# A change to a kernel

A Trainium2 kernel in raw Bass. Each change is traced through the code before it is run; then its result is given, and at the end why.

## The inputs

From the reference program:

~~~python
kernel_name = 'mk_perceiver_d1_seqx_r2_ac9f15'
~~~

The reference program's inputs, by name, type and shape:

~~~text
x: float32 [1, 256, 2048]
ctx_4096: float32 [1, 25088, 2048]
L0_attn_Wq: float32 [2048, 64, 32]
L0_attn_bq: float32 [64, 32]
L0_attn_Wk: float32 [2048, 64, 8]
L0_attn_bk: float32 [64, 8]
L0_attn_Wv: float32 [2048, 64, 8]
L0_attn_bv: float32 [64, 8]
L0_ffn_W_base: float32 [2048, 2048]
L0_ffn_b_base: float32 [2048]
L0_ffn_W_gate: float32 [8, 2048]
L0_ffn_A: float32 [8, 16, 2048]
L0_ffn_B: float32 [8, 2048, 16]
~~~

## The kernel

This version passes the check below. Parts that the changes do not touch are left out, as marked.

~~~python
from contextlib import ExitStack
import concourse.bass as bass
from concourse import mybir
F32 = mybir.dt.float32
U32 = mybir.dt.uint32
ALU = mybir.AluOpType
ACT = mybir.ActivationFunctionType
AX = mybir.AxisListType
F32R = mybir.dt.float32r
BF16 = mybir.dt.bfloat16
P = 128
BANK = 512
# ... lines 13 to 23 left out
def perceiver_block(nc, x, ctx, wq, bq, wk, bk, wv, bv, w_base, b_base, w_gate, lora_a, lora_b, out):
    _, TOK, DIM = x.shape
# ... lines 26 to 29 left out
    EXPERTS, RANK, _ = lora_a.shape
    OUTF = w_base.shape[0]
    TT = TOK // P
    DC = DIM // P
    KB = 512
# ... lines 35 to 38 left out
    ER = EXPERTS * RANK
    AG = ER + EXPERTS
    SCALE = 1.0 / float(DH) ** 0.5
    FB = OUTF // KB
    OCT = P // 8
    SQ = 32
    QR = P // SQ
    QF = DIM // QR
    RG = KB // SQ
    HALF = QF // 2
    CH = DC // 2
# ... lines 50 to 84 left out
    with ExitStack() as stack:
# ... lines 86 to 121 left out
        win = put(at_probs + 12 * KIB, "win", [P, P // SQ, DIM // QR])
# ... lines 123 to 126 left out
        b_nat = put(at_b, "b_nat", [P, DC, ER])
        quads = put(at_b, "quads", [P, TT, QR, P])
# ... lines 129 to 139 left out
        iota8 = sb("iota8", [P, EXPERTS])
# ... lines 141 to 201 left out
        gate_e = late("gate_e", [P, TT, EXPERTS])
        gate_s = late("gate_s", [P, TT])
        gate_r = late("gate_r", [P, TT])
        gate_p = late("gate_p", [P, TT, EXPERTS])
# ... lines 206 to 210 left out
        pick = late("pick", [P, TT, 2, EXPERTS])
        route = late("route", [P, TT, EXPERTS])
# ... lines 213 to 223 left out
        lg = late("lg", [P, TT, EXPERTS])
# ... lines 225 to 234 left out
        x_loaded = [[sem(f"x_loaded{t}_{half}") for half in range(2)] for t in range(TT)]
# ... lines 236 to 264 left out
        probs_moved = [sem(f"probs_moved{q}") for q in range(TT)]
# ... lines 266 to 269 left out
        acc_updated = sem("acc_updated")
# ... lines 271 to 290 left out
        b_loaded = sem("b_loaded")
# ... lines 292 to 294 left out
        att_shifted = sem("att_shifted")
        att_exped = sem("att_exped")
        att_out = sem("att_out")
        att_recip = sem("att_recip")
        att_normed = sem("att_normed")
        att_back = sem("att_back")
        a_summed = sem("a_summed")
        base_first = sem("base_first")
        base_kept = [sem(f"base_kept{t}") for t in range(TT)]
        o_kept = sem("o_kept")
        oc_ready = sem("oc_ready")
        router_kept = sem("router_kept")
        x1b_ready = sem("x1b_ready")
        x1_summed = sem("x1_summed")
        router_done = sem("router_done")
        gate_max = sem("gate_max")
        gate_exped = sem("gate_exped")
        hw_ready = sem("hw_ready")
        hwt_done = sem("hwt_done")
        hwt_ready = sem("hwt_ready")
        base_done = sem("base_done")
        y_ready = sem("y_ready")
        stored = sem("stored")
        x_dram = x[0].rearrange("(t p) d -> p t d", p=P)
        out_dram = out[0].rearrange("(t p) d -> p t d", p=P)
        wk_rows = wk.rearrange("(a c i) d h -> a i c (d h)", a=QR, i=SQ)
        wv_rows = wv.rearrange("(a c i) d h -> a i c (d h)", a=QR, i=SQ)
        wq_rows = wq_dram.rearrange("(a c i) n -> a i c n", a=QR, i=SQ)
        def w_hi(w):
            return (more_hi if w >= MORE_W and w // RING_CH % 2 else ch_hi)[:, w % RING_CH, :]
        def w_lo(w):
            return (more_lo if w >= MORE_W and w // RING_CH % 2 else ch_lo)[:, w % RING_CH, :]
        class Turn:
            def __init__(self, i, step, off=0):
                self.i, self.step, self.off, self.parity = i, step, off, (1 + step) % 2
                self.first = isinstance(i, int) and i < 0
# ... lines 331 to 337 stand in the diff
                return self.i * (2 * n) + n * (2 * self.off + 1 + self.step) + plus
        def x0_part(part, k):
            return part[:, k // TT * 4:k // TT * 4 + 4, k % TT * P:(k % TT + 1) * P]
        def piece_of(v, by_tiles):
            return (v % PIECES, v // PIECES) if by_tiles else (v // TT, v % TT)
        def out_bank(v, by_tiles):
            return END_BANKS[v] if by_tiles else OUT_BANK + v % 2
        FIRST = Turn(-1, 1)
        START = (Turn(0, 0), Turn(0, 1))
        PAIRS = (NB - 3) // 2
        WQ_PAIRS = DC // 2
        LAST_M = PAIRS - WQ_PAIRS
        assert LAST_M == OUTF // P - 1
        REST = (Turn(PAIRS, 0), Turn(PAIRS, 1))
        PIECE_AFTER = {6: 0, 8: 1, 9: 2, 11: 3, 13: 4, 15: 5}
        LATE_AFTER = {0: 6, 1: 7}
        SECOND_PIECE_AFTER = {7: 0, 8: 1, 9: 2, 11: 3, 13: 4, 15: 5}
        def in_pairs(eng, work):
            with eng.Fori(1, WQ_PAIRS) as i:
                for step in range(2):
                    work(Turn(i, step))
        def in_w_pairs(eng, work):
            with eng.Fori(0, PAIRS - WQ_PAIRS) as m:
                for step in range(2):
                    work(Turn(m, step, WQ_PAIRS), m)
        block = stack.enter_context(nc.Block())
        @block.sync
        def _(sp):
            def load_rows(j, src):
                sp.dma_start(raw[:, j % 2], src).then_inc(raw_loaded[j], 16)
            def ctx_rows(row0, j):
                return ctx[0, bass.ds(row0, KB), j * BANK:(j + 1) * BANK].rearrange("(t p) d -> p t d", p=P)
            def load_quarters(h, src, to=quart, done=quart_loaded):
                for a in range(QR):
                    sp.dma_start(to[a * SQ:(a + 1) * SQ, h], src(a)).then_inc(done[h], 16)
            def ctx_quarter(row0, h):
                return lambda a: ctx[0, bass.ds(row0, KB), a * QF + h * HALF:a * QF + (h + 1) * HALF].rearrange(
                    "(r j) x -> j r x", j=SQ)
            def load_in_chunks(to, src, a, done):
                sp.dma_start(to.rearrange("p (c a i) -> p a c i", a=QR, i=SQ)[:, a],
                             src[:, a * QF:(a + 1) * QF].rearrange("p (c i) -> p c i", i=SQ)).then_inc(done, 16)
            def load_win(m):
                for a in range(QR):
# ... lines 381 to 390 left out
            for t in range(TT):
                for half in range(2):
                    cols = slice(half * DIM // 2, (half + 1) * DIM // 2)
                    sp.dma_start(x_in[:, t, cols], x_dram[:, t, cols]).then_inc(x_loaded[t][half], 16)
# ... lines 395 to 397 left out
            for j in range(2):
                load_rows(j, ctx_rows(0, j))
            load_quarters(1, ctx_quarter(KB, 1))
            for j in range(2):
                sp.wait_ge(nat_ready[j], 1)
                load_rows(j + 2, ctx_rows(0, j + 2))
            def next_quarters(turn, h, src):
                sp.wait_ge(chunk_transposed, turn.times(DC, CH * (h + 1)))
                load_quarters(h, src)
            def move_next_probs(turn, q):
                sp.wait_ge(probs_ready, turn.times(TT, q + 1))
                for b in range(QR):
                    sp.dma_start(quads[b * SQ:(b + 1) * SQ, q], probs[:, q, b * P:(b + 1) * P]).then_inc(probs_moved[q], 16)
            def next_block(turn, m=None):
                step = turn.step if m is not None else None
                quarter = ctx_quarter
                next_quarters(turn, 0, quarter(turn.times(KB, KB), 0))
                if step == 1:
                    store_turned(m, 3)
                for j in range(2):
                    sp.wait_ge(nat_ready[j + 2], turn.times(1))
                    load_rows(j, ctx_rows(turn.times(KB), j))
                if step == 0:
                    store_turned(m, 0)
                if step == 1:
                    store_turned(m, 4)
                next_quarters(turn, 1, quarter(turn.times(KB, KB), 1))
                if step == 0:
                    store_turned(m, 1)
                for j in range(2):
                    if j == 1 and step == 1:
                        sp.wait_ge(wt_stored[4], m * 16 + 16)
                    sp.wait_ge(nat_ready[j], turn.times(1, 1))
                    load_rows(j + 2, ctx_rows(turn.times(KB), j + 2))
                    if j == 0 and step == 1:
                        sp.wait_ge(wt_stored[3], m * 16 + 16)
# ... lines 434 to 451 stand in the diff
            last_row0 = REST[1].times(KB)
            sp.wait_ge(chunk_transposed, DC * (NB - 1) + CH)
            store_turned(LAST_M, 3)
            for j in range(2):
                sp.wait_ge(nat_ready[j + 2], NB - 1)
# ... lines 457 to 464 stand in the diff
                             b_.rearrange("(a d) h -> a (d h)", a=1)).then_inc(bias_loaded, 16)
            load_w_rows(0, wk_rows)
            sp.wait_ge(nat_ready[0], NB)
            load_rows(2, ctx_rows(last_row0, 2))
            store_turned(LAST_M, 4)
            sp.wait_ge(nat_ready[1], NB)
            load_rows(3, ctx_rows(last_row0, 3))
            for k in range(5):
                sp.wait_ge(wt_stored[k], 16 * (LAST_M + 1))
            load_w_rows(1, wk_rows)
            for j in range(2, PIECES):
                sp.wait_ge(nat_ready[j], NB)
                load_w_rows(j, wk_rows)
            sp.dma_start(side_rows[32:32 + REP, 0:QKC],
                         bq.rearrange("d (g j) -> j (d g)", j=REP), allow_slow_non_contiguous=True).then_inc(bias_loaded, 16)
            for a in range(QR):
                load_in_chunks(side_rows[64:64 + EXPERTS, :], w_gate, a, gate_loaded)
            for n, rows in ((1, wq_rows), (2, wv_rows)):
                for j in range(PIECES):
                    sp.wait_ge(nat_ready[j], NB + n)
                    load_w_rows(j, rows)
            def store_qk(n, w, of):
                for t in range(TT):
                    sp.wait_ge(qk_split, TT * n + t + 1)
                    for at, slots in STACK_RUNS[w]:
                        sp.dma_start(qk_dram[w, t, at:at + slots.stop - slots.start].rearrange("s g m d -> m (s g) d"),
                                     of[:, t, slots].rearrange("p s (g d) -> p (s g) d", d=DH)).then_inc(qk_stored, 16)
            def heads_back(w, to):
                sp.wait_ge(qk_stored, 3 * TT * (2 - w) * 16)
                for m in range(0, P, SLICE):
                    for t in range(TT):
                        at = P // TT * t
                        sp.dma_start(to[at:at + STACK, m:m + SLICE],
                                     qk_dram[w, t, :, :, m:m + SLICE].rearrange("s g m d -> (s g) m d")).then_inc(qk_back, 16)
            store_qk(0, 1, k_nat)
            sp.wait_ge(nat_ready[0], NB + 3)
            for a in range(QR):
# ... lines 502 to 516 left out
        def _(pool):
            pool.memset(ident[:, :], 0.0).then_inc(consts_set, 1)
            pool.memset(ones[:, :], 1.0).then_inc(consts_set, 1)
            pool.iota(iota8[:, :], [[1, EXPERTS]], base=0, channel_multiplier=0,
# ... lines 521 to 527 left out
            for t in range(TT):
                pool.memset(acc[:, t, :], 0.0).then_inc(acc_updated, 1)
# ... lines 530 to 540 left out
            with pool.Fori(0, WQ_PAIRS) as i:
                for step in range(2):
                    pool.dma_start(wq_in[:], wq[bass.ds(i * (2 * P) + step * P, P)].rearrange("p d h -> p (d h)")
                                   ).then_inc(wq_loaded, 16)
                    split_block(Turn(i, step), range(2))
                    pool.wait_ge(wq_loaded, i * 32 + 16 * step + 16)
                    pool.tensor_tensor(w4[:, :, 0], w4[:, :, 0], w4[:, :, 1], ALU.add).then_inc(wq_half, 1)
                    pool.tensor_tensor(w4[:, :, 2], w4[:, :, 2], w4[:, :, 3], ALU.add).then_inc(wq_half, 1)
                    pool.wait_ge(wq_half, i * 4 + 2 * step + 2)
                    pool.tensor_tensor(wq_out[:], w4[:, :, 0], w4[:, :, 2], ALU.add).then_inc(wq_summed, 1)
                    pool.wait_ge(wq_summed, i * 2 + step + 1)
                    pool.dma_start(wq_dram[bass.ds(i * (2 * P) + step * P, P)], wq_out[:]).then_inc(wq_stored, 16)
                    pool.wait_ge(wq_stored, i * 32 + 16 * step + 16)
                    split_block(Turn(i, step), range(2, PIECES))
# ... lines 555 to 562 left out
            def w_pair(turn, m):
                if turn.step == 1:
# ... lines 565 to 594 left out
            def sums(src, out, rows, before):
                quads = src[rows].rearrange("p (n j) -> p n j", j=REP)
                first, second = half_sum[0][rows], half_sum[1][rows]
                pool.tensor_tensor(first, quads[:, :, 0], quads[:, :, 1], ALU.add).then_inc(a_summed, 1)
                pool.tensor_tensor(second, quads[:, :, 2], quads[:, :, 3], ALU.add).then_inc(a_summed, 1)
                pool.wait_ge(a_summed, before + 2)
                for c in range(PC):
                    cols = slice(c * P, (c + 1) * P)
                    to = out[rows, cols].rearrange("p (a b g) -> p b a g", a=QR, b=PC)
                    pool.tensor_tensor(to, first[:, cols].rearrange("p (b a g) -> p b a g", a=QR, b=PC),
                                       second[:, cols].rearrange("p (b a g) -> p b a g", a=QR, b=PC),
                                       ALU.add).then_inc(a_summed, 1)
                pool.wait_ge(a_summed, before + 2 + PC)
            pool.wait_ge(gate_loaded, 16 * QR)
            sums(side_rows, gate_sum, slice(64, 64 + EXPERTS), 0)
            pool.wait_ge(a_loaded, 16 * QR)
            sums(a_nat, a_sum, slice(0, P), 2 + PC)
# ... lines 612 to 620 left out
            def add_bias(piece):
                t, cols = piece // FB, slice(piece % FB * KB, (piece % FB + 1) * KB)
# ... lines 623 to 625 left out
                pool.tensor_tensor(x2_b[:, t, cols], acc[:, t, cols], b_base_all[:, cols], ALU.add).then_inc(x1b_ready, 1)
# ... lines 627 to 633 left out
        def _(act):
# ... lines 635 to 646 left out
            def hi_chunk(number, c):
                act.wait_ge(chunk_transposed, number + 1)
                if not isinstance(number, int) or number >= RING_CH:
# ... lines 650 to 659 left out
            def softmax(turn, q):
# ... lines 661 to 663 left out
                if turn.by_dma:
                    to = to.rearrange("p (b t j) -> p t b j", b=QR, t=KT)
                    of = of.rearrange("p (t b j) -> p t b j", b=QR, t=KT)
# ... lines 667 to 671 left out
            def probs_group(turn, q):
                if turn.by_dma:
# ... lines 674 to 677 left out
            def row_piece(turn, j):
                hi_piece(j, turn.times(16, 16), turn.times(8, 2 * j + 2 - 8), None if turn.first else out_ready)
            def late_row_piece(turn, j):
                hi_piece(j, turn.times(16), turn.times(8, 2 * j + 2 - 16), None if turn.second else out_ready)
# ... lines 682 to 684 left out
            def iteration(turn):
                late = {} if turn.first else {8: 2, 11: 3} if turn.second else {LEAD: 2, 7: 3}
                for c in range(LEAD, DC if turn.last else DC + LEAD):
                    hi_chunk(turn.times(DC, c), c)
                    if c == LEAD and not turn.first:
                        for q in range(TT):
                            softmax(turn, q)
                    if c == (7 if turn.second else 5) and not turn.first:
# ... lines 693 to 696 left out
                    rows = FIRST_ROWS if turn.first else SECOND_ROWS if turn.second else ROWS
# ... lines 698 to 779 left out
            def v_group(k):
                t, half = k // 2, k % 2
                act.wait_ge(plain_done, H_V + k + 1)
                for j in range(2):
                    rows, col = slice(DH * j, DH * (j + 1)), (KVH + 1) * j + 4 * half
# ... lines 785 to 795 left out
            for w in range(RING_CH, PRE_W + RING_CH):
# ... lines 797 to 801 left out
                if k == GATE_AFTER:
                    hi_group(G_GATE, G_GATE, ag_hi[:, :, ER:AG],
                             ps[:, MID_BANK + G_GATE % 2, 0:DC * EXPERTS].rearrange("p (c n) -> p c n", c=DC))
# ... lines 805 to 807 left out
                if k == GSUM_AFTER:
                    hi_group(G_GSUM, G_GSUM, sum_hi[:, :, ER:AG],
                             ps[:, MID_BANK + G_GSUM % 2, 0:PC * EXPERTS].rearrange("p (c n) -> p c n", c=PC))
# ... lines 811 to 834 left out
            for half in range(2):
                act.wait_ge(att_back, half + 1)
                for t in range(TT):
                    act.activation(o_nat[:, t].rearrange("p (d g) -> p g d", g=KVH)[:, 4 * half:4 * half + 4, :],
                                   ps[:, MID_BANK + half, :].rearrange("p (g t d) -> p t g d", g=4, t=TT)[:, t],
                                   ACT.Copy, accum_out=o_sum[:, t, half:half + 1]).then_inc(o_kept, 1)
# ... lines 841 to 859 left out
        def _(dve):
# ... lines 861 to 871 left out
            def lo_x_tile(g0, tile):
                for k in range(tile * X_GROUPS // TT, (tile + 1) * X_GROUPS // TT):
                    c, t = slice((k % 4) * 4, (k % 4) * 4 + 4), slice((k // 4) * P, (k // 4 + 1) * P)
# ... lines 875 to 885 left out
            def normalise(t, src, dst):
                to = dst[:, t, :].rearrange("p (c a i) -> p a c i", a=QR, i=SQ)
                from_ = src[:, t, :].rearrange("p (a c i) -> p a c i", a=QR, i=SQ)
# ... lines 889 to 897 left out
            factors(0, slice(0, TT), 1, ln_a, ln_b)
            for t in range(TT):
                normalise(t, x_in, x_hat0)
            def lo_x0(k):
                lo_group(G_X0 + k, x0_part(xt_lo, k), bank4(X0_BANKS[k % X_RING]), x0_part(xt_hi, k))
            for k in range(X_GROUPS - LEAD):
                lo_x0(k)
            def transpose_chunk(number, c, blocks):
                if not isinstance(number, int) or number >= RING_TR:
                    dve.wait_ge(chunk_split, number + 1 - RING_TR)
                zeroth = isinstance(number, int) and number < DC
                if c % CH == 0:
                    if zeroth:
                        dve.wait_ge(quart0_loaded[c // CH % 2], 16 * QR)
                    else:
                        dve.wait_ge(quart_loaded[c // CH % 2], blocks)
                src = (quart0 if zeroth else quart)[:, c // CH % 2].rearrange("p r (c i) -> p c r i", i=SQ)[:, c % CH]
                dve.transpose(tr[:, c % RING_TR, :].rearrange("p (r i) -> p r i", i=SQ), src).then_inc(chunk_transposed, 1)
            def lo_chunk(number, c):
                dve.wait_ge(chunk_hi, number + 1)
                dve.tensor_tensor(ch_lo[:, c % RING_CH, :], tr[:, c % RING_TR, :], ch_hi[:, c % RING_CH, :].bitcast(F32),
                                  ALU.subtract).then_inc(chunk_split, 1)
            for c in range(AHEAD):
                transpose_chunk(c, c, 0)
            for c in range(LEAD):
                lo_chunk(c, c)
                transpose_chunk(c + AHEAD, c + AHEAD, 0)
                lo_x0(X_GROUPS - LEAD + c)
            def maximum(turn, q):
                new, old = 1 - turn.parity, turn.parity
                if q == 0:
                    dve.wait_ge(max_ready, turn.times(TT))
                    dve.wait_ge(scores_ready, turn.times(1))
                else:
                    dve.wait_ge(chunk_used, turn.times(DC))
                dve.tensor_reduce(blk_max[:, q:q + 1], ps[:, SCORE_BANK + TT * new + q, :], AX.X, ALU.max,
                                  negate=True).then_inc(blkmax_ready, 1)
                dve.wait_ge(blkmax_ready, turn.times(TT, q + 1 - TT))
                dve.tensor_tensor(neg_max[:, new, q:q + 1], neg_max[:, old, q:q + 1],
                                  blk_max[:, q:q + 1], ALU.min).then_inc(max_ready, 1)
            def rescale(turn):
                dve.wait_ge(acc_updated, turn.times(8, 2 - 8))
                dve.wait_ge(denom_ready, turn.times(1))
                dve.wait_ge(alpha_ready, turn.times(TT))
                dve.tensor_tensor(denom_s[:, :], denom[:, :], alpha[:, 1 - turn.parity, :], ALU.mult).then_inc(denom_scaled, 1)
                dve.wait_ge(denom_scaled, turn.times(1))
                dve.tensor_tensor(denom[:, :], denom_s[:, :], row_sum[:, :], ALU.add).then_inc(denom_ready, 1)
            def add_pieces(turn, vs):
                for v in vs:
                    dc, q = piece_of(v, turn.over)
                    piece = acc[:, q, dc * BANK:(dc + 1) * BANK]
                    dve.wait_ge(out_ready, turn.times(8, v + 1 - 8))
                    dve.scalar_tensor_tensor(piece, piece, alpha[:, 1 - turn.parity, q:q + 1],
                                             ps[:, out_bank(v, turn.over), :],
                                             ALU.mult, ALU.add).then_inc(acc_updated, 1)
            def add_late_piece(turn, v):
                dc, q = piece_of(v, False)
                piece = acc[:, q, dc * BANK:(dc + 1) * BANK]
                dve.wait_ge(out_ready, turn.times(8, v + 1 - 16))
# ... lines 957 to 963 stand in the diff
                src = probs[:, q].rearrange("p (t m) -> p t m", t=KT) if turn.by_dma else bank4(q)
                lo_group(turn.times(TT, G_PT + q - TT), pt_lo[:, q], src, pt_hi[:, q])
            ADD_AFTER = {10: 0, 12: 1, 13: 2, 15: 3, 17: 4}
            ADD_LATE_AFTER = {3: 5, 5: 6, 7: 7}
            def turn_win(m, k):
                if k == 0:
                    dve.wait_ge(win_loaded, m * 64 + 64)
                elif k < 4:
                    if k >= 2:
                        dve.wait_ge(wt_stored[k - 2], m * 16 + 16)
                else:
                    dve.wait_ge(win_summed, m + 1)
                if k < 4:
                    src, dst = win[:].rearrange("p r (c i) -> p c r i", i=SQ)[:, 4 * k:4 * k + 4], stages[k % 2]
                else:
                    src, dst = stage[:].rearrange("p (r c i) -> p c r i", r=4, i=SQ), stage2
                dve.transpose(dst[:].rearrange("p (c r j) -> p c r j", c=4, j=SQ), src).then_inc(win_turned, 1)
            def iteration(turn, m=None):
                lagging = not turn.first and not turn.second
                if not turn.first:
                    for q in range(TT):
                        maximum(turn, q)
                for c in range(LEAD, DC if turn.last else DC + LEAD):
                    lo_chunk(turn.times(DC, c), c)
                    if c in ADD_LATE_AFTER and lagging:
                        add_late_piece(turn, ADD_LATE_AFTER[c])
                    if c == (7 if turn.second else 5) and not turn.first:
                        if turn.by_dma:
                            for q in range(TT):
# ... lines 993 to 1003 stand in the diff
                        turn_win(m, TURN_AFTER[turn.step, c])
            iteration(FIRST)
            for turn in START:
                iteration(turn)
            in_pairs(dve, iteration)
            in_w_pairs(dve, iteration)
            for turn in REST:
                iteration(turn, LAST_M)
            for q in range(TT):
                maximum(end, q)
            add_pieces(REST[1], (4,))
            for v in (5, 6):
                add_late_piece(end, v)
            probs_group(end, 0)
            add_late_piece(end, 7)
            rescale(end)
            dve.wait_ge(denom_ready, NB + 1)
            link(dve.reciprocal(denom_s[:, :], denom[:, :]))
            link(dve.tensor_tensor(old_scale[:, :], alpha[:, 1 - end.parity, :], denom_s[:, :], ALU.mult))
            dve.wait_ge(x_again, 16)
            rescaled = {}
            def piece_at(v):
                dc, q = piece_of(v, True)
                return dc, q, slice(dc * BANK, (dc + 1) * BANK)
            def old_piece(v):
                dc, q, cols = piece_at(v)
                chain[0] += 1
                rescaled[v] = chain[0]
                dve.scalar_tensor_tensor(acc[:, q, cols], acc[:, q, cols], old_scale[:, q:q + 1], x_nat[:, q, cols],
                                         ALU.mult, ALU.add).then_inc(dve_step, 1)
            def finish_piece(v):
                dc, q, cols = piece_at(v)
                dve.wait_ge(dve_step, rescaled[v])
                dve.wait_ge(out_ready, end.times(8, v + 1 - 8))
                dve.scalar_tensor_tensor(acc[:, q, cols], ps[:, out_bank(v, True), :], denom_s[:, q:q + 1], acc[:, q, cols],
                                         ALU.mult, ALU.add).then_inc(acc_updated, 1)
                dve.wait_ge(acc_updated, 8 * (NB - 1) + 2 + v + 1)
                last = dve.bn_stats(stats[:, q, dc, :], acc[:, q, cols])
                if dc == PIECES - 1:
                    link(last)
            def normalise_half(t, half):
                to = x_nat[:, t, half * DIM // 2:(half + 1) * DIM // 2].rearrange("p (c a i) -> p a c i", a=QR, i=SQ)
                from_ = acc[:, t, :].rearrange("p (a c i) -> p a c i", a=QR, i=SQ)[:, :, half * CH:(half + 1) * CH]
# ... lines 1047 to 1059 left out
            factors(1, slice(0, 1), 0, ln_a, ln_b)
            for half in range(2):
                normalise_half(0, half)
# ... lines 1063 to 1072 left out
            factors(1, slice(1, 2), 1, ln_a, ln_b)
            for half in range(2):
                normalise_half(1, half)
# ... lines 1076 to 1131 left out
            for w in range(RING_CH, PRE_W + RING_CH):
# ... lines 1133 to 1138 left out
                if k == GATE_AFTER:
                    lo_group(G_GATE, ag_lo[:, :, ER:AG],
                             ps[:, MID_BANK + G_GATE % 2, 0:DC * EXPERTS].rearrange("p (c n) -> p c n", c=DC), ag_hi[:, :, ER:AG])
                if k == SUM_AFTER:
                    lo_group(G_SUM, sum_lo[:, :, 0:ER], bank4(MID_BANK + G_SUM % 2), sum_hi[:, :, 0:ER])
                if k == GSUM_AFTER:
                    lo_group(G_GSUM, sum_lo[:, :, ER:AG],
                             ps[:, MID_BANK + G_GSUM % 2, 0:PC * EXPERTS].rearrange("p (c n) -> p c n", c=PC), sum_hi[:, :, ER:AG])
# ... lines 1147 to 1178 left out
            for t in range(TT):
# ... lines 1180 to 1182 left out
                dve.tensor_scalar(oc_nat[:, t, :].rearrange("p (c a x) -> p a c x", c=PC, a=QR),
                                  o_nat[:, t, :].rearrange("p (a c x) -> p a c x", c=PC, a=QR),
# ... lines 1185 to 1208 left out
            factors(2, slice(0, TT), 1, ln3_a, ln3_b, of=var3)
# ... lines 1210 to 1221 left out
            link(dve.tensor_tensor(gate_p[:, :, :], gate_e[:, :, :],
                                   gate_r[:, :].unsqueeze(2).broadcast_to([P, TT, EXPERTS]), ALU.mult))
# ... lines 1224 to 1241 left out
            for t in range(TT):
                dve.tensor_tensor(hw[:, t, :].rearrange("p (e r) -> p e r", e=EXPERTS),
                                  router_u[:, t, 0:ER].rearrange("p (e r) -> p e r", e=EXPERTS),
                                  route[:, t, :].unsqueeze(2).broadcast_to([P, EXPERTS, RANK]),
# ... lines 1246 to 1251 left out
            def with_base(ob):
                for t in range(TT):
                    piece = slice(ob * KB, (ob + 1) * KB)
                    link(dve.scalar_tensor_tensor(x2_b[:, t, piece], base_x[:, t, piece], ln3_a[:, t:t + 1], x2_b[:, t, piece],
                                                  ALU.mult, ALU.add))
            def result(ob):
                for t in range(TT):
                    piece = slice(ob * KB, (ob + 1) * KB)
# ... lines 1260 to 1273 left out
        def _(pe):
# ... lines 1275 to 1279 left out
            def group(g, bank, ins, back=RING):
                if not isinstance(g, int) or g >= back:
# ... lines 1282 to 1285 left out
            def x_groups(n, g0, src, tiles=range(TT)):
                for k in [k for k in range(X_GROUPS) if k // 4 in tiles]:
                    if k % 2 == 0:
                        pe.wait_ge(xhat_ready, TT + k // 2 + 1)
                    if k % 4 == 0 or k == 6:
                        pe.wait_ge(acc_updated, 8 * (NB - 1) + 2 + PIECES + k // 3)
# ... lines 1292 to 1308 left out
            def chunk_scores(turn, c):
                if turn.first and c % 4 == 0:
                    pe.wait_ge(lo_drained, G_X0 + TT * (c // 4 + 1))
                pe.wait_ge(chunk_split, turn.times(DC, c + 1))
                for q in range(TT):
                    last = product(SCORE_BANK + TT * turn.parity + q, x_part(xt_hi, c, q), x_part(xt_lo, c, q),
                                   ch_hi[:, c % RING_CH, :], ch_lo[:, c % RING_CH, :], start=(c == 0), stop=(c == DC - 1))
                    if q == 0 and c == DC - 1:
                        last.then_inc(scores_ready, 1)
                last.then_inc(chunk_used, 1)
            def probs_group(turn, q):
                pe.wait_ge(probs_ready, turn.times(TT, q + 1 - TT))
                group(turn.times(TT, G_PT + q - TT), q, [probs[:, q, a * P:(a + 1) * P] for a in range(4)])
            def weighted_piece(turn, v):
                if turn.over and v in (0, PIECES - 1):
                    pe.wait_ge(lo_drained, turn.times(TT, G_PT - 1 + (v > 0)))
                elif turn.by_dma and v < TT:
                    pe.wait_ge(lo_drained, turn.times(TT, G_PT - 1 + v))
                elif v == 0:
                    pe.wait_ge(lo_drained, turn.times(TT, G_PT))
                dc, q = piece_of(v, turn.over)
                pe.wait_ge(nat_ready[dc], turn.times(1))
                if not turn.over or v < TT:
                    pe.wait_ge(acc_updated, turn.times(8, v + 1 - 8))
                for t in range(KT):
                    last = product(out_bank(v, turn.over), pt_hi[:, q, t, :], pt_lo[:, q, t, :],
                                   nat_hi[:, dc, t, :], nat_lo[:, dc, t, :], start=(t == 0), stop=(t == KT - 1))
                last.then_inc(out_ready, 1)
            def late_piece(turn, v):
                dc, q = piece_of(v, False)
                pe.wait_ge(nat_ready[dc], turn.times(1, -1))
                pe.wait_ge(acc_updated, turn.times(8, v + 1 - 16))
                for t in range(KT):
                    last = product(out_bank(v, False), pt_hi[:, q, t, :], pt_lo[:, q, t, :],
                                   nat_hi[:, dc, t, :], nat_lo[:, dc, t, :], start=(t == 0), stop=(t == KT - 1))
                last.then_inc(out_ready, 1)
            def iteration(turn):
                lagging = not turn.first and not turn.second
                for c in range(DC):
# ... lines 1348 to 1354 stand in the diff
                    if c in pieces and not turn.first:
                        weighted_piece(turn, pieces[c])
            iteration(FIRST)
            for turn in START:
                iteration(turn)
            in_pairs(pe, iteration)
            in_w_pairs(pe, lambda turn, m: iteration(turn))
            for turn in REST:
                iteration(turn)
            end = Turn(NB // 2, 0)
            for q in range(TT):
                late_piece(end, 6 + q)
                probs_group(end, q)
            for v in range(TT * PIECES):
                weighted_piece(end, v)
                if v == PIECES + 1:
                    x_groups(1, G_X1, x_nat, tiles=(0,))
            bias = (side_rows[0:1, 0:QKC], side_rows[32:32 + REP, 0:QKC], side_rows[0:1, QKC:2 * QKC])
            bias_ones = (ones[0:1, :], ones[32:32 + REP, :], ones[0:1, :])
            def projection(n, c, t):
                last = product(QKV_BANKS[n] + t, x_part(xt_hi, c, t), x_part(xt_lo, c, t),
                               nat_hi[:, c // 4, c % 4, :], nat_lo[:, c // 4, c % 4, :],
                               start=False, stop=(c == DC - 1))
                if c == DC - 1:
                    last.then_inc(qkv_done, 1)
                elif c % 4 == 3 and t == TT - 1:
                    last.then_inc(w_used, 1)
            def projection_bias(n, t):
                pe.matmul(ps[:, QKV_BANKS[n] + t, :], bias_ones[n], bias[n], start=True, stop=False)
            pe.wait_ge(bias_loaded, 3 * 16)
            pe.wait_ge(acc_updated, 8 * (NB - 1) + 2 + PIECES)
            for t in range(TT):
                pe.wait_ge(lo_drained, G_X1 + X_GROUPS // TT * t + (1 if t else PIECES))
                projection_bias(0, t)
                for c in range(DC):
                    if c % 4 == 0:
                        pe.wait_ge(nat_ready[c // 4], NB + 1)
                        pe.wait_ge(lo_drained, G_X1 + X_GROUPS // TT * t + c // 4 + 1)
                    projection(0, c, t)
                    if t == 0 and c == DC - 1:
                        x_groups(1, G_X1, x_nat, tiles=(1,))
            for n in (1, 2):
                if n == 1:
                    pe.wait_ge(acc_updated, 8 * NB + 2)
                if n == 2:
                    pe.wait_ge(qk_rested, TT)
                for t in range(TT):
                    projection_bias(n, t)
                for c in range(DC):
                    if c % 4 == 0:
                        pe.wait_ge(nat_ready[c // 4], NB + n + 1)
                    for t in range(TT):
                        projection(n, c, t)
            def split_done(w):
                if by_pool(w):
                    pe.wait_ge(pool_split, pool_splits(w))
                else:
                    pe.wait_ge(chunk_split, dve_splits(w))
            def base_chunk(w):
                ob, c = w // DC, w % DC
                split_done(w)
                for t in range(TT):
                    if c == 0 and ob:
                        pe.wait_ge(base_kept[t], ob)
                    last = product(t, x_part(xt_hi, c, t), x_part(xt_lo, c, t),
                                   w_hi(w), w_lo(w), start=(c == 0), stop=(c == DC - 1))
                    if c == DC - 1 and t == 0:
# ... lines 1422 to 1429 stand in the diff
                                         start=True, stop=True)
                last.then_inc(att_scores, 1)
            def chunk_cols(src, c):
                return src[:, c * P:(c + 1) * P]
            def gate_group(g, src, count):
                pe.wait_ge(lo_drained, g - 1)
                for c in range(count):
                    last = pe.transpose(ps[:, MID_BANK + g % 2, c * EXPERTS:(c + 1) * EXPERTS],
                                        chunk_cols(src[64:64 + EXPERTS], c),
                                        ident[64:64 + EXPERTS, 64:64 + EXPERTS])
                last.then_inc(group_done, 1)
            for w in range(PRE_W):
                base_chunk(w)
                if w in A_AFTER:
                    if 0 in A_AFTER[w]:
                        pe.wait_ge(a_loaded, 16 * QR)
                        pe.wait_ge(qk_rested, 2 * TT)
                    for g in A_AFTER[w]:
                        group(G_A + g, MID_BANK + (G_A + g) % 2, [chunk_cols(a_nat, 4 * g + a) for a in range(4)])
                if w == GATE_AFTER:
                    pe.wait_ge(gate_loaded, 16 * QR)
                    gate_group(G_GATE, side_rows, DC)
                if w == SUM_AFTER:
                    pe.wait_ge(a_summed, 2 * (2 + PC))
                    group(G_SUM, MID_BANK + G_SUM % 2, [chunk_cols(a_sum, a) for a in range(PC)])
                if w == GSUM_AFTER:
                    gate_group(G_GSUM, gate_sum, PC)
                if w in V_AFTER:
                    if 0 in V_AFTER[w]:
                        for t in range(TT):
                            pe.wait_ge(v_copied[t], 2)
                    for k in V_AFTER[w]:
                        t, half = k // 2, k % 2
                        plain_group(H_V + k, [v_dup[:, t, 4 * half + a].rearrange("p r e -> p (r e)") for a in range(4)])
                if w == PRE_W - 2:
                    pe.wait_ge(qk_back, 16 * 2 * TT * (P // SLICE))
                    pe.wait_ge(lo_drained, G_GSUM + 1)
                    pair_scores(0)
            pair_scores(1)
            def rows_out(oo):
                pe.wait_ge(plain_drained, h_att(oo) + 1)
                if oo == 8:
                    pe.wait_ge(att_normed, 2)
                for mm in range(4):
                    col = (oo % 8 // 2 * 4 + mm) * 2 * (KVH + 1)
                    for t in range(TT):
                        last = pe.matmul(ps[64 * t:64 * t + DH, OUT_BANK + oo % 2, col:col + 2 * (KVH + 1)],
                                         att_t[:, oo % 4, mm, 64 * t:64 * t + DH], v_t[:, t, 4 * oo + mm, :],
                                         start=True, stop=True)
                last.then_inc(att_out, 1)
            def router_chunks(first, end_):
                for c in range(first, end_):
                    for t in range(TT):
                        if c == 0:
                            pe.wait_ge(base_kept[t], FB)
                        last = product(t, x_part(xt_hi, c, t), x_part(xt_lo, c, t), ag_hi[:, c, :], ag_lo[:, c, :],
                                       start=(c == 0), stop=(c == DC - 1))
                    if c == DC - 1:
                        last.then_inc(router_done, 1)
            for o in range(OCT + 2):
                if 2 <= o < OCT:
                    pe.wait_ge(att_shifted, o - 1)
                    pair_scores(o)
                if 1 <= o <= OCT:
# ... lines 1494 to 1500 stand in the diff
                    rows_out(o - 2)
                if o < OCT:
                    for w in range(W_AT[o], W_AT[o + 1]):
                        base_chunk(w)
                if o == OCT:
                    router_chunks(0, 4)
            router_chunks(4, 8)
            pe.wait_ge(att_normed, 4)
            for g in range(KVH):
                last = pe.transpose(ps[:, MID_BANK + g // 4, (g % 4) * P:(g % 4 + 1) * P], o_norm[:, g, :], ident[:, :])
                if g % 4 == 3:
                    last.then_inc(att_back, 1)
            router_chunks(8, 14)
            pe.wait_ge(plain_drained, h_att(OCT - 1) + 1)
            for t in range(TT):
                pe.wait_ge(oc_ready, t + 1)
                group(G_OC + t, PLAIN_BANK + t, [chunk_cols(oc_nat[:, t], c) for c in range(PC)], back=t + 1)
            router_chunks(14, DC)
            for t in range(TT):
                pe.wait_ge(lo_drained, G_OC + t + 1)
                if t == 0:
                    pe.wait_ge(o_kept, 2 * TT)
                for c in range(PC):
                    last = product(MID_BANK + t, x_part(oc_hi, c, t), x_part(oc_lo, c, t), sum_hi[:, c, :], sum_lo[:, c, :],
                                   start=(c == 0), stop=(c == PC - 1))
                last.then_inc(router_done, 1)
            def sum_chunks(ob):
                for c in range(PC):
                    w = BASE_W + PC * ob + c
                    split_done(w)
                    for t in range(TT):
                        last = product(SUM_BANKS[ob] + t, x_part(oc_hi, c, t), x_part(oc_lo, c, t),
                                       w_hi(w), w_lo(w), start=(c == 0))
                    last.then_inc(chunk_used, 1)
            def experts_out(ob):
                for t in range(TT):
# ... lines 1537 to 1553 left out
STACK_RUNS = (((0, slice(0, 3)), (3, slice(0, 2)), (5, slice(0, 1))), ((0, slice(0, 3)), (3, slice(1, 3)), (5, slice(2, 3))))
# ... lines 1555 to 1582 left out
~~~

## The check

Each version is built for the chip and then run in the instruction-level simulator with its race detector on. The run must end, and the outputs must be finite and agree with the reference within bounds. A version can fail by a data race, a semaphore race, a deadlock, NaN or inf, wrong values, a read of memory that it has not written, or a refusal by the build. The simulator fills memory that was never written with NaN and refuses most reads of bytes that still belong to an earlier tile.

## Change 1, to the kernel above

~~~diff
--- before.py
+++ after.py
@@ -331,7 +331,7 @@
                 self.last = isinstance(i, int) and 2 * i + 1 + step == NB - 1
                 self.over = isinstance(i, int) and 2 * i + 1 + step == NB
                 self.second = isinstance(i, int) and 2 * i + 1 + step == 1
-                self.by_dma = not (self.first or self.second or self.over)
+                self.by_dma = not (isinstance(i, int) and 2 * i + 1 + step <= 2 or self.over)
             def times(self, n, plus=0):
                 if isinstance(self.i, int):
                     return n * (2 * self.i + 1 + self.step) + plus
@@ -434,18 +434,22 @@
                         load_win(m + 1)
                 if step == 0:
                     store_turned(m, 2)
-                for q in range(TT):
-                    move_next_probs(turn, q)
+                if not (turn.first or turn.second):
+                    for q in range(TT):
+                        move_next_probs(turn, q)
             for turn in START:
                 next_block(turn)
             in_pairs(sp, next_block)
             sp.wait_ge(wq_stored, 16 * DC)
             load_win(0)
             in_w_pairs(sp, next_block)
-            def load_expert(e):
-                sp.dma_start(b_nat[:, :, e * RANK:(e + 1) * RANK],
-                             lora_b[e].rearrange("(o p) r -> p o r", p=P)).then_inc(b_loaded, 16)
+            def load_experts(half):
+                cols = slice(half * CH, (half + 1) * CH)
+                for e in range(EXPERTS):
+                    sp.dma_start(b_nat[:, cols, e * RANK:(e + 1) * RANK],
+                                 lora_b[e].rearrange("(o p) r -> p o r", p=P)[:, cols]).then_inc(b_loaded, 16)
             next_block(REST[0], LAST_M)
+            load_experts(1)
             def load_w_rows(j, src):
                 for a in range(QR):
                     sp.dma_start(w_rows[j][a * SQ:(a + 1) * SQ], src[a][:, 4 * j:4 * j + 4, :]).then_inc(w_rows_loaded[j], 16)
@@ -457,8 +461,7 @@
                 load_rows(j, ctx_rows(last_row0, j))
             sp.dma_start(x_nat[:], x_dram).then_inc(x_again, 16)
             sp.wait_ge(lo_drained, G_PT + TT * (NB - 1))
-            for e in range(EXPERTS):
-                load_expert(e)
+            load_experts(0)
             sp.wait_ge(chunk_transposed, DC * NB)
             for col, b_ in enumerate((bk, bv)):
                 sp.dma_start(side_rows[0:1, col * QKC:(col + 1) * QKC],
@@ -957,7 +960,7 @@
                 dve.scalar_tensor_tensor(piece, piece, alpha[:, turn.parity, q:q + 1], ps[:, out_bank(v, False), :],
                                          ALU.mult, ALU.add).then_inc(acc_updated, 1)
             def turn_probs(turn, q):
-                dve.wait_ge(probs_moved[q], turn.times(16 * QR, -16 * QR))
+                dve.wait_ge(probs_moved[q], turn.times(16 * QR, -2 * 16 * QR))
                 dve.transpose(probs[:, q].rearrange("p (t i a) -> p t a i", t=KT, a=QR),
                               quads[:, q].rearrange("p a (t j) -> p t a j", t=KT)).then_inc(group_done, 1)
             def probs_group(turn, q):
@@ -993,11 +996,10 @@
                                 turn_probs(turn, q)
                         for q in range(TT):
                             probs_group(turn, q)
+                        rescale(turn)
                     n = c + AHEAD
                     if n < DC or not turn.last:
                         transpose_chunk(turn.times(DC, n), n, turn.times(16 * QR, 16 * QR * (n // DC)))
-                    if c == 7 and not turn.first:
-                        rescale(turn)
                     if c in ADD_AFTER and not turn.first:
                         add_pieces(turn, (ADD_AFTER[c],))
                     if m is not None and (turn.step, c) in TURN_AFTER:
@@ -1348,7 +1350,7 @@
                     chunk_scores(turn, c)
                     if c in LATE_AFTER and lagging:
                         late_piece(turn, LATE_AFTER[c])
-                    if c == 3 and turn.second:
+                    if c == (3 if turn.second else 1) and not (turn.first or turn.by_dma):
                         for q in range(TT):
                             probs_group(turn, q)
                     pieces = SECOND_PIECE_AFTER if turn.second else PIECE_AFTER
@@ -1422,8 +1424,8 @@
                         last.then_inc(base_first, 1)
                 last.then_inc(chunk_used, 1)
             def pair_scores(o):
-                for t in range(TT):
-                    for m in range(8 * o, 8 * o + 8):
+                for m in range(8 * o, 8 * o + 8):
+                    for t in range(TT):
                         at = slice(P // TT * t, P // TT * t + STACK)
                         last = pe.matmul(ps[64 * t:64 * t + DH, MID_BANK + o % 2, (m % 8) * DH:(m % 8 + 1) * DH],
                                          q_t[at, m, :], k_t[at, m, :],
@@ -1494,7 +1496,7 @@
                     pe.wait_ge(att_exped, o)
                     plain_group(h_att(o - 1), [att_e[:, (o - 1) % 2, a * P:(a + 1) * P] for a in range(4)])
                     if o == B_STEP:
-                        pe.wait_ge(b_loaded, 16 * EXPERTS)
+                        pe.wait_ge(b_loaded, 2 * 16 * EXPERTS)
                         for k in range(DC // 4):
                             plain_group(H_B + k, [b_nat[:, 4 * k + a, :] for a in range(4)])
                 if o >= 2:
~~~

### Trace

1. The hunks, in order.
 - `Turn.by_dma`: block numbers up to 2 no longer count as by-DMA.
 - SP `next_block`: `move_next_probs` is skipped for first and second turns (`quads`, `probs_moved`).
 - SP `load_expert` becomes `load_experts(half)`. Half 1 is issued after `next_block(REST[0], LAST_M)`, half 0 at the old place (`b_nat`, `b_loaded`).
 - DVE `turn_probs`: the offset of the `probs_moved` wait goes from -64 to -128.
 - DVE `iteration`: `rescale(turn)` moves from its own `c == 7` test into the probs block (`acc_updated`, `denom`, `alpha`).
 - PE `iteration`: transposes of probs at c 3 for the second turn, at c 1 for other turns that are neither first nor by-DMA (banks 0 and 1, `group_done`).
 - PE `pair_scores`: the t and m loops are swapped (`MID_BANK`).
 - PE: the `b_loaded` wait is doubled.

2. Turn numbers. For an integer i, `times(n, plus)` returns `n * (2 * self.i + 1 + self.step) + plus`, so the block number is 2i+1+step. FIRST is 0, START is 1 and 2, the loop from `Fori(1, WQ_PAIRS)` starts at 3, REST is NB-2 and NB-1, and `end` is NB. The new expression makes 0, 1, 2 and NB not by-DMA. Loop turns have a symbolic i, so `isinstance` fails and they are by-DMA. REST passes the `<= 2` test as by-DMA. Turn 2 is the only turn whose mode changes in an executed iteration.

3. Does the DMA count still match? `move_next_probs(turn, q)` waits for `probs_ready` at TT*n+q+1, the batch that turn n+1 consumes. Skipping n = 1 drops the batch for turn 2, which no longer uses DMA. Turn n = 2 then makes the first move, for turn 3, adding QR*16 = 64. `turn_probs` in turn 3 waits for 3*64 - 128 = 64, turn 4 for 128, and turn NB-1 for 64*(NB-3), the number of moves made by n = 2..NB-2. The counts agree.

4. Does the PE supply turn 2? PE waits there for `probs_ready` at TT*1+q+1 and then runs `group(turn.times(TT, G_PT + q - TT), q, ...)`, in place of the DVE transpose that raised `group_done`. `lo_group` on DVE reads `bank4(q)`, since `turn.by_dma` is false. At c 1 `late_piece(turn, 7)` precedes the groups in PE program order, and the Trainium skill's TensorE page says matmuls start and complete in program order. So `group_done` follows the late reads of `pt_hi`. The body of `group` is partly left out, so the bank-free wait is not visible.

5. The moved `rescale`. Its first wait is `dve.wait_ge(acc_updated, turn.times(8, 2 - 8))`, which is 8*(n-1)+2: 2 for n = 1, 10 for n = 2, 18 for n = 3. Who has incremented by then? The printed increments are two memsets of `acc` on the pool (`.then_inc(acc_updated, 1)` per t), and one each from `add_pieces`, `add_late_piece` and, at the end only, `finish_piece`. Eight pieces per turn plus 2 also fits `finish_piece`'s wait, `8 * (NB - 1) + 2 + v + 1`.

6. Turn 1 by hand on DVE. `second` is true, so the probs block is at c 7 and `rescale` stays there. It needs 2, which the memsets give. `ADD_AFTER = {10: 0, 12: 1, 13: 2, 15: 3, 17: 4}` then adds pieces 0 to 4, so `acc_updated` reaches 7. Pieces 5, 6 and 7 of turn 1 are left for turn 2 through `ADD_LATE_AFTER = {3: 5, 5: 6, 7: 7}`.

7. Turn 2 by hand on DVE. `lagging` is true. At c 3, piece 5 makes the count 8. At c 5, `add_late_piece(turn, 6)` makes it 9. The block at `c == (7 if turn.second else 5)` follows in the same trip: `probs_group` for q 0 and 1, then the new `rescale(turn)`. It waits for 10.

8. Can anything else bring the tenth increment? Piece 7 of turn 1 is added only by `add_late_piece(turn, 7)` at c 7, on the same DVE stream, two trips after the blocked wait. PE's `late_piece` raises only `out_ready`. `finish_piece` is also DVE code, after all iterations. The pool memsets are already counted in the 2. DVE therefore waits for an increment that its own later instruction would make.

9. Was the old place consistent with these counts? There `rescale` stood under `c == 7`, after the late-piece line of the same trip, so the count was 2+5+3 = 10 and the wait was met. At the end, `add_late_piece(end, 7)` likewise precedes `rescale(end)`. This confirms the count in step 5. Every later lagging turn has the same shape: at c 5 it has 8*(n-1)+1 and needs one more.

10. Does the stall stop the rest? With DVE stopped, no further `chunk_split` or `chunk_transposed` arrives. ACT then waits in `hi_chunk`, PE in `chunk_scores`, and SP in `next_quarters`. Nothing breaks the wait.

11. Remaining places. `load_experts` makes two DMAs per expert, each adding 16, which gives the new wait `2 * 16 * EXPERTS`. `quads` takes TT*QR*P*4 = 4096 bytes per partition if TT is 2 (`8` pieces per turn over 4 banks of columns). With DC 16 and ER 128, half 1 of `b_nat` starts at 8*128*4 = 4096, just past `quads`. That half is reached only after the stall. In `pair_scores` the output partitions of t 0 and t 1 are 0-63 and 64-127, different quadrants of one bank, which the PSUM page of the Trainium skill allows at the same time. The last product still carries the increment.

12. Weighing. The certain fault is the self-wait of DVE in turn 2 at c 5, met on every schedule near the start of the run, before the B loads and the pair scores execute. No race was found in the changed lines that come earlier. The forecast is a hang: `acc_updated` stays at 9 while `rescale` asks for 10.

Verdict before the run: it deadlocks (chance of passing: 3 in 100).

### Result

The version deadlocked.

~~~text
DeadlockException: Deadlock detected!
simulate(): machine quiescent with 21 timeline(s) still parked — deadlock:
  core 0 I-1564: parked on SemWait { wait: SyncWait { sync_type: semaphore, id: 129, ant_name: Some("chunk_transposed"), wait_mode: sem_ge_imm, wait_value: Some(41), wait_reg: None }, receive_overhead_ns: 4 }
  core 0 I-214: parked on SemWait { wait: SyncWait { sync_type: semaphore, id: 129, ant_name: Some("chunk_transposed"), wait_mode: sem_ge_imm, wait_value: Some(48), wait_reg: None }, receive_overhead_ns: 0 }
  core 0 I-3002: parked on SemWait { wait: SyncWait { sync_type: semaphore, id: 147, ant_name: Some("acc_updated"), wait_mode: sem_ge_imm, wait_value: Some(10), wait_reg: None }, receive_overhead_ns: 11 }
  core 0 I-4981: parked on SemWait { wait: SyncWait { sync_type: semaphore, id: 131, ant_name: Some("chunk_split"), wait_mode: sem_ge_imm, wait_value: Some(39), wait_reg: None }, receive_overhead_ns: 29 }
  core 0 I-971: parked on SemWait { wait: SyncWait { sync_type: semaphore, id: 124, ant_name: Some("nat_hi_ready"), wait_mode: sem_ge_reg, wait_value: None, wait_reg: Some("Pool_tmp_968") }, receive_overhead_ns: 35 }
[cut]
~~~

## Trying a fix

Steps 5 to 8 already found this fault: I-3002, parked on `acc_updated` at 10, is the first wait of `rescale` in turn 2, called at c 5, while `add_late_piece(turn, 7)` at c 7 makes the tenth increment. With that wait kept, the call must follow that piece, as under `c == 7`.

~~~diff
--- before.py
+++ after.py
@@ -997,8 +997,9 @@
                         for q in range(TT):
                             probs_group(turn, q)
-                        rescale(turn)
                     n = c + AHEAD
                     if n < DC or not turn.last:
                         transpose_chunk(turn.times(DC, n), n, turn.times(16 * QR, 16 * QR * (n // DC)))
+                    if c == 7 and not turn.first:
+                        rescale(turn)
                     if c in ADD_AFTER and not turn.first:
                         add_pieces(turn, (ADD_AFTER[c],))
~~~

At c 7 the late piece comes first in the same trip, so the count is 2+5+3 = 10 in turn 2 and 8*(n-1)+2 in each later lagging turn. Turn 1 still needs only 2. The repair adds no wait. The risk lies in parts the stall hid: the early half of `b_nat` beside `quads`, whose distance rests on ER being 128, and the swapped loops of `pair_scores`. The counts printed for them agree. Chance of passing: 77 in 100.

The patched version passed the check.

The run confirms that with `rescale` called under `c == 7` the check passes; the patched version was not run on a chip. The patch cures the fault and adds no order beyond the original: it restores the old place exactly, and gives up only the earlier `rescale`. Another place was `ADD_LATE_AFTER`, with pieces 6 and 7 both added by c 5, which no run tested. The remaining hunks passed together, so none is proven alone.

## Why change 1 failed

The deciding rule comes from the code: a wait cannot be met by a later instruction of its own queue. Before the change, the `c == 7` place after the `add_late_piece` line of the same trip protected the wait. A chip would hang too (not run): the wait and the increment sit in one in-order queue.

The trace in hindsight. The trace's forecast was right, and steps 5 to 8 decided it. Recounted, the counts hold. Step 11 missed a point about `pair_scores`: t 0 and t 1 also read different row tiles (`at` starts at partition 0 and at `P // TT`), and for two TensorE writes from different row tiles the PSUM page quotes AWS that they cannot access one bank at the same time, while its measured error is for one bank and quadrant. So that page does not plainly allow the swapped order. The message confirms step 10's stalled ACT, PE and SP waits and DC 16, which step 11 assumed. Step 4's bank-free wait rested on left-out lines. The patched version keeps the rest of the change, so the `probs_moved` counts, the `load_experts` halves and the loop swap in `pair_scores` drew no objection from the checker; on a chip they are not run. No second fault showed.

To carry over. When a block holding a semaphore wait moves earlier in one engine's stream, recount that semaphore at the new place and check that no increment it needs is issued later on the same engine, or on another engine only after something that this engine does later; then ask whether the wait guards anything the block touches.
